# Separate output row buffers in the last phase (`phase_back3`), with reloads and stores of the residual rows synchronised apart

A Trainium2 kernel in raw Bass, reviewed for correctness before it was run.

## The reference

~~~python
import numpy as np
import jax
import jax.numpy as jnp
def _softmax(x, axis=-1):
    return jax.nn.softmax(x, axis=axis)
def _gelu(x):
    return jax.nn.gelu(x, approximate=True)
def _silu(x):
    return jax.nn.silu(x)
def _sigmoid(x):
    return jax.nn.sigmoid(x)
def _layernorm(x, axis=-1, eps=1e-5):
    m = jnp.mean(x, axis=axis, keepdims=True)
    v = jnp.var(x, axis=axis, keepdims=True)
    return (x - m) / jnp.sqrt(v + eps)
def _scatter_add(tgt, idx, src, axis=0):
    return tgt.at[idx].add(src)
def _segment_sum(src, seg, n):
    return jax.ops.segment_sum(src, seg, n)
kernel_name = 'mk_conv_preact_d4_conv_nhwc32_ff3963'
def setup_inputs(seed: int = 0):
    np.random.seed(seed)
    _w = jnp.asarray
    def _rec_inputs():
        import jax
        import jax.numpy as jnp
        _gk = jax.random.key(seed)
        x = 7.22e-05 + 1 * jax.random.normal(jax.random.fold_in(_gk, 1), (64, 64, 64, 32), jnp.float32)
        return x
    x = _rec_inputs()
    def _L0_conv_setup():
        import jax, jax.numpy as jnp
        import numpy as np
        D = H = W = 64
        C_IN = 32
        C_OUT = 32
        M1 = M2 = M3 = 16
        key = jax.random.key(seed)
        ks = jax.random.split(key, 9)
        scale = 1.0 / (C_IN * C_OUT)
        wshape = (C_IN, C_OUT, M1, M2, M3)
        u = lambda k: jax.random.uniform(k, wshape, minval=-scale, maxval=scale, dtype=jnp.float32)
        return {'x': jax.random.normal(ks[0], (D, H, W, C_IN), dtype=jnp.float32), 'w1r': u(ks[1]), 'w1i': u(ks[2]), 'w2r': u(ks[3]), 'w2i': u(ks[4]), 'w3r': u(ks[5]), 'w3i': u(ks[6]), 'w4r': u(ks[7]), 'w4i': u(ks[8])}
    _L0_conv_all = _L0_conv_setup()
    _L0_conv_in = {k: v for k, v in _L0_conv_all.items() if k in ('w1r', 'w1i', 'w2r', 'w2i', 'w3r', 'w3i', 'w4r', 'w4i', )}
    del _L0_conv_all
    def _L1_conv_setup():
        import jax, jax.numpy as jnp
        import numpy as np
        GRID_SIZE = 5
        SPLINE_ORDER = 3
        GRID_RANGE = (-1.0, 1.0)
        NUM_BASIS = GRID_SIZE + SPLINE_ORDER
        def _spline_bases(x, grid, spline_order):
            xg = x[..., None]
            bases = ((xg >= grid[:-1]) & (xg < grid[1:])).astype(x.dtype)
            for k in range(1, spline_order + 1):
                left = (xg - grid[:-(k + 1)]) / (grid[k:-1] - grid[:-(k + 1)]) * bases[..., :-1]
                right = (grid[k + 1:] - xg) / (grid[k + 1:] - grid[1:-k]) * bases[..., 1:]
                bases = left + right
            return bases
        key = jax.random.key(seed)
        k1, k2 = jax.random.split(key)
        x = jax.random.normal(k1, (16, 256, 256, 32), dtype=jnp.float32)
        bound = GRID_RANGE[1] - GRID_RANGE[0]
        grid = jnp.linspace(GRID_RANGE[0] - SPLINE_ORDER * bound / GRID_SIZE, GRID_RANGE[1] + SPLINE_ORDER * bound / GRID_SIZE, GRID_SIZE + 2 * SPLINE_ORDER + 1).astype(jnp.float32)
        W = jax.random.normal(k2, (32, NUM_BASIS), dtype=jnp.float32) * 0.1
        return {'x': x, 'grid': grid, 'W': W}
    _L1_conv_all = _L1_conv_setup()
    _L1_conv_in = {k: v for k, v in _L1_conv_all.items() if k in ('grid', 'W', )}
    del _L1_conv_all
    def _L2_conv_setup():
        import jax, jax.numpy as jnp
        from jax import lax
        import numpy as np
        @jax.custom_vjp
        def ste_sign(x):
            return jnp.where(x >= 0, 1.0, -1.0).astype(x.dtype)
        def _ste_fwd(x):
            return (ste_sign(x), x)
        def _ste_bwd(x, g):
            return (g * (jnp.abs(x) <= 1.0).astype(g.dtype),)
        ste_sign.defvjp(_ste_fwd, _ste_bwd)
        key = jax.random.key(seed)
        k1, k2 = jax.random.split(key)
        B, H, Wd, Cin = (16, 256, 256, 32)
        M, kh, kw, Cout = (4, 3, 3, 32)
        x = jax.random.normal(k1, (B, H, Wd, Cin), dtype=jnp.float32)
        W = jax.random.normal(k2, (M, kh, kw, Cin, Cout), dtype=jnp.float32)
        b = jnp.zeros((M, Cout), dtype=jnp.float32)
        return {'x': x, 'W': W, 'b': b}
    _L2_conv_all = _L2_conv_setup()
    _L2_conv_in = {k: v for k, v in _L2_conv_all.items() if k in ('W', 'b', )}
    del _L2_conv_all
    def _L3_conv_setup():
        import jax, jax.numpy as jnp
        import numpy as np
        B, H, Wd, C = (8, 512, 512, 32)
        MODES = 32
        key = jax.random.key(seed)
        k1, k2 = jax.random.split(key)
        x = jax.random.normal(k1, (B, H, Wd, C), dtype=jnp.float32)
        scale = (2.0 / (C + C)) ** 0.5
        W = jax.random.normal(k2, (MODES, MODES, C, C), dtype=jnp.float32) * scale
        return {'x': x, 'W': W}
    _L3_conv_all = _L3_conv_setup()
    _L3_conv_in = {k: v for k, v in _L3_conv_all.items() if k in ('W', )}
    del _L3_conv_all
    return {
        "x": x,
        "L0_conv_w1r": _L0_conv_in["w1r"],
        "L0_conv_w1i": _L0_conv_in["w1i"],
        "L0_conv_w2r": _L0_conv_in["w2r"],
        "L0_conv_w2i": _L0_conv_in["w2i"],
        "L0_conv_w3r": _L0_conv_in["w3r"],
        "L0_conv_w3i": _L0_conv_in["w3i"],
        "L0_conv_w4r": _L0_conv_in["w4r"],
        "L0_conv_w4i": _L0_conv_in["w4i"],
        "L1_conv_grid": _L1_conv_in["grid"],
        "L1_conv_W": _L1_conv_in["W"],
        "L2_conv_W": _L2_conv_in["W"],
        "L2_conv_b": _L2_conv_in["b"],
        "L3_conv_W": _L3_conv_in["W"],
    }
def reference(x, L0_conv_w1r, L0_conv_w1i, L0_conv_w2r, L0_conv_w2i, L0_conv_w3r, L0_conv_w3i, L0_conv_w4r, L0_conv_w4i, L1_conv_grid, L1_conv_W, L2_conv_W, L2_conv_b, L3_conv_W):
    import jax
    import jax.numpy as jnp
    def _L0_conv_ref(x, w1r, w1i, w2r, w2i, w3r, w3i, w4r, w4i):
        import jax, jax.numpy as jnp
        import numpy as np
        D = H = W = 64
        C_IN = 32
        C_OUT = 32
        M1 = M2 = M3 = 16
        d, h, w, c = x.shape
        fft_d, fft_h, fft_w = (2 * d - 1, 2 * h - 1, 2 * w - 1)
        X = jnp.fft.rfftn(x, s=(fft_d, fft_h, fft_w), axes=(0, 1, 2), norm='ortho')
        freq_d, freq_h, freq_w = (X.shape[0], X.shape[1], X.shape[2])
        w1 = w1r + 1j * w1i
        w2 = w2r + 1j * w2i
        w3 = w3r + 1j * w3i
        w4 = w4r + 1j * w4i
        m1 = min(w1r.shape[2], (freq_d + 1) // 2)
        m2 = min(w1r.shape[3], (freq_h + 1) // 2)
        m3 = min(w1r.shape[4], freq_w)
        w1s = w1[:, :, :m1, :m2, :m3]
        w2s = w2[:, :, :m1, :m2, :m3]
        w3s = w3[:, :, :m1, :m2, :m3]
        w4s = w4[:, :, :m1, :m2, :m3]
        oc1 = jnp.einsum('dhwi,iodhw->dhwo', X[:m1, :m2, :m3, :], w1s)
        oc2 = jnp.einsum('dhwi,iodhw->dhwo', X[:m1, -m2:, :m3, :], w2s)
        oc3 = jnp.einsum('dhwi,iodhw->dhwo', X[-m1:, :m2, :m3, :], w3s)
        oc4 = jnp.einsum('dhwi,iodhw->dhwo', X[-m1:, -m2:, :m3, :], w4s)
        out_ft = jnp.zeros((freq_d, freq_h, freq_w, w1r.shape[1]), dtype=jnp.complex64)
        out_ft = out_ft.at[:m1, :m2, :m3, :].set(oc1)
        out_ft = out_ft.at[:m1, -m2:, :m3, :].set(oc2)
        out_ft = out_ft.at[-m1:, :m2, :m3, :].set(oc3)
        out_ft = out_ft.at[-m1:, -m2:, :m3, :].set(oc4)
        y = jnp.fft.irfftn(out_ft, s=(fft_d, fft_h, fft_w), axes=(0, 1, 2), norm='ortho')
        return y[:d, :h, :w, :]
    def _L1_conv_ref(x, grid, W):
        import jax, jax.numpy as jnp
        import numpy as np
        GRID_SIZE = 5
        SPLINE_ORDER = 3
        GRID_RANGE = (-1.0, 1.0)
        NUM_BASIS = GRID_SIZE + SPLINE_ORDER
        def _spline_bases(x, grid, spline_order):
            xg = x[..., None]
            bases = ((xg >= grid[:-1]) & (xg < grid[1:])).astype(x.dtype)
            for k in range(1, spline_order + 1):
                left = (xg - grid[:-(k + 1)]) / (grid[k:-1] - grid[:-(k + 1)]) * bases[..., :-1]
                right = (grid[k + 1:] - xg) / (grid[k + 1:] - grid[1:-k]) * bases[..., 1:]
                bases = left + right
            return bases
        bases = _spline_bases(x, grid, SPLINE_ORDER)
        return jnp.einsum('...ck,ck->...c', bases, W)
    def _L2_conv_ref(x, W, b):
        import jax, jax.numpy as jnp
        from jax import lax
        import numpy as np
        @jax.custom_vjp
        def ste_sign(x):
            return jnp.where(x >= 0, 1.0, -1.0).astype(x.dtype)
        def _ste_fwd(x):
            return (ste_sign(x), x)
        def _ste_bwd(x, g):
            return (g * (jnp.abs(x) <= 1.0).astype(g.dtype),)
        ste_sign.defvjp(_ste_fwd, _ste_bwd)
        xq = ste_sign(x)
        wq = ste_sign(W)
        w_sum = wq.sum(axis=0)
        y = lax.conv_general_dilated(xq, w_sum, window_strides=(1, 1), padding='SAME', dimension_numbers=('NHWC', 'HWIO', 'NHWC'))
        return y + b.sum(axis=0)
    def _L3_conv_ref(x, W):
        import jax, jax.numpy as jnp
        import numpy as np
        B, H, Wd, C = (8, 512, 512, 32)
        MODES = 32
        modes = W.shape[0]
        h, w = (x.shape[1], x.shape[2])
        xf = jnp.fft.rfft2(x, axes=(1, 2))
        low = xf[:, :modes, :modes, :]
        out_low = jnp.einsum('bxyc,xycd->bxyd', low, W.astype(xf.dtype))
        out_f = jnp.pad(out_low, ((0, 0), (0, xf.shape[1] - modes), (0, xf.shape[2] - modes), (0, 0)))
        return jnp.fft.irfft2(out_f, s=(h, w), axes=(1, 2))
    def _gn(v, G=16, eps=1e-5):
        B_, H_, W_, C_ = v.shape
        g = v.reshape(B_, H_, W_, G, C_ // G)
        m = jnp.mean(g, axis=(1, 2, 4), keepdims=True)
        s = jnp.var(g, axis=(1, 2, 4), keepdims=True)
        return ((g - m) / jnp.sqrt(s + eps)).reshape(v.shape)
    def _ln_c(v, eps=1e-6):
        m = jnp.mean(v, axis=-1, keepdims=True)
        s = jnp.var(v, axis=-1, keepdims=True)
        return (v - m) / jnp.sqrt(s + eps)
    def _ln_t(v, eps=1e-5):
        m = jnp.mean(v, axis=-1, keepdims=True)
        s = jnp.var(v, axis=-1, keepdims=True)
        return (v - m) / jnp.sqrt(s + eps)
    def _to_tokens(v):
        B_, H_, W_, C_ = v.shape
        return v.reshape(B_, H_ * W_, C_)
    def _from_tokens(t, like):
        return t.reshape(like.shape)
    x = x + _L0_conv_ref(_gn(x), L0_conv_w1r, L0_conv_w1i, L0_conv_w2r, L0_conv_w2i, L0_conv_w3r, L0_conv_w3i, L0_conv_w4r, L0_conv_w4i)
    x = x + _L1_conv_ref(_gn(x), L1_conv_grid, L1_conv_W)
    x = x + _L2_conv_ref(_gn(x), L2_conv_W, L2_conv_b)
    x = x + _L3_conv_ref(_gn(x), L3_conv_W)
    return x
_drawn_inputs = setup_inputs
def setup_inputs(seed=0):
    import zlib
    import numpy as np
    out = dict(_drawn_inputs(seed))
    spreads = {'L2_conv_b': (0.0, 0.8)}
    factors = {'L0_conv_w1r': 19.075,
     'L0_conv_w1i': 19.951,
     'L0_conv_w2r': 19.535,
     'L0_conv_w2i': 7.508,
     'L0_conv_w3r': 7.283,
     'L0_conv_w3i': 19.463,
     'L0_conv_w4r': 19.106,
     'L0_conv_w4i': 19.271,
     'L3_conv_W': 2.73}
    for name, (base, spread) in spreads.items():
        noise = np.random.default_rng([zlib.crc32(name.encode()), seed]).standard_normal(out[name].shape)
        drawn = base * np.exp(spread * noise) if base else spread * noise
        out[name] = jnp.asarray(drawn.astype(out[name].dtype))
    for name, factor in factors.items():
        out[name] = (out[name] * factor).astype(out[name].dtype)
    return out
~~~

## The kernel before

This version passed the check below.

Parts that the change does not touch are left out, as marked.

~~~python
from contextlib import ExitStack
import concourse.bass as bass
from concourse import mybir
F32 = mybir.dt.float32
BF16 = mybir.dt.bfloat16
ALU = mybir.AluOpType
ACT = mybir.ActivationFunctionType
AX_X = mybir.AxisListType.X
D = H = W = 64
C = 32
G = 16
PAIR = 2
NP = D // PAIR
M = 16
KH = 2 * M
KW = M
M3 = 32
KNOTS, BASES, ORDER = 12, 8, 3
MID = 5
EPS = 1e-5
ROW = W * C
def later(i):
# ... lines 23 to 31 left out
class Places:
    def __init__(self, nc, ctx, tag):
        self.nc, self.ctx, self.tag = nc, ctx, tag
    def sb(self, name, shape, dt=F32):
        return self.ctx.enter_context(self.nc.sbuf_tensor(f"{self.tag}_{name}", shape, dt))
    def ps(self, name, cols=512):
        return self.ctx.enter_context(self.nc.psum_tensor(f"{self.tag}_{name}", [128, cols], F32))
    def sem(self, name):
        return self.ctx.enter_context(self.nc.semaphore(f"{self.tag}_{name}"))
# ... lines 41 to 74 left out
def row_stats_start(dve, st, i, x):
    xg = x.rearrange("p (w g c) -> p g w c", g=G, c=2)
    for g in range(G):
        ins = dve.bn_stats(st.bn[:, g, :], xg[:, g])
    ins.then_inc(st.s_bn, 1)
    dve.wait_ge(st.s_bn, i + 1)
# ... lines 81 to 93 left out
def row_stats_end(dve, st, i, p):
    dve.wait_ge(st.s_pv, i + 1)
    dve.tensor_reduce(st.vr[:, :, :], st.pv.rearrange("p (d g c) -> p d g c", d=PAIR, c=2), AX_X,
                      ALU.add).then_inc(st.s_vr, 1)
    if later(i):
        dve.wait_ge(st.s_rstd, i - 1)
    dve.wait_ge(st.s_vr, i + 1)
# ... lines 101 to 113 left out
def phase_forward(nc, x, consts, spectra_dram):
    with ExitStack() as ctx:
        pl = Places(nc, ctx, "A")
        X = [pl.sb(f"x{p}", [128, ROW]) for p in range(2)]
        XN = [pl.sb(f"xn{p}", [128, ROW]) for p in range(2)]
        hw = [pl.sb(f"rows{p}", [128, 4 * 512]) for p in range(2)]
        Z = [pl.sb(f"z{p}", [128, PAIR, KH, 8]) for p in range(2)]
# ... lines 121 to 136 left out
        def _(sp):
            for dst, name in ((fh, "fh0"), (fw, "fw0"), (st.avg, "avg"), (st.var, "var")):
                sp.dma_start(dst[:], consts[name]).then_inc(s_const, 16)
            def load(i, p, j):
                if later(i):
                    sp.wait_ge(st.s_xn, i - 1)
                sp.dma_start(X[p][:, :], xv[i]).then_inc(x_in[p], 16)
            steps(sp, NP, load)
        @block.scalar
        def _(act):
            def step(i, p, j):
                for b in range(4):
                    act.wait_ge(s_h, 4 * i + b + 1)
                    if b == 0 and later(i):
                        act.wait_ge(s_w, i - 1)
                    act.activation(hw[p][:, b * 512:(b + 1) * 512], P_h[b][:, :], ACT.Copy).then_inc(s_rows, 1)
# ... lines 153 to 162 left out
        def _(pool):
            pool.memset(st.mhalf[:, :, :], -0.5).then_inc(st.s_mh, 1)
            pool.wait_ge(st.s_mh, 1)
            def root(i, p, j):
                if later(i):
                    pool.wait_ge(s_z, 2 * (i - 1))
                row_stats_root(pool, st, i, p)
            steps(pool, NP, root)
        @block.vector
        def _(dve):
            def stats(i, p, j):
                dve.wait_ge(x_in[p], 16 * (j + 1))
                row_stats_start(dve, st, i, X[p][:, :])
                row_stats_middle(dve, st, i)
                if later(i):
                    dve.wait_ge(s_h, 4 * (i - 1))
                dve.wait_ge(st.s_mu, i + 1)
                center(dve, st, st.mu[:, :], X[p][:, :], XN[p][:, :])
                row_stats_end(dve, st, i, p)
            def step(i, p, j):
# ... lines 183 to 185 left out
                dve.wait_ge(st.s_rstd, i + 1)
                if later(i):
                    dve.wait_ge(z_out[p], 64 * j)
                for half in range(2):
# ... lines 190 to 199 left out
        def _(pe):
            pe.wait_ge(s_const, 64)
            def step(i, p, j):
# ... lines 203 to 213 left out
                pe.wait_ge(s_rows, 4 * i + 4)
                if later(i):
                    pe.wait_ge(s_z, 2 * (i - 1))
                hv = hw[p][:, :].rearrange("p (g r n) -> p r g n", g=G, r=2)
# ... lines 218 to 227 left out
def phase_depth(nc, consts, spectra_dram, weights, modes_dram, images_dram):
    with ExitStack() as outer:
        S = outer.enter_context(nc.sbuf_tensor("B_modes", [128, 32, 512], F32))
        plo = Places(nc, outer, "B")
        WT = [plo.sb(f"w{p}", [128, C, M * M]) for p in range(2)]
# ... lines 233 to 244 left out
        with ExitStack() as ctx:
            pl = Places(nc, ctx, "B1")
            D1 = pl.sb("d1", [128, 4, KW, 256])
            T = [pl.sb(f"t{p}", [128, KH, C]) for p in range(2)]
            fd = pl.sb("fd", [128, 4, 32])
            P = [[pl.ps(f"p{p}{hh}") for hh in range(2)] for p in range(2)]
# ... lines 251 to 255 left out
            def lay_out(copy, eng, c2, i, p, j):
                if later(i):
                    eng.wait_ge(s_f, 2 * (i - 1))
                src = D1[:].rearrange("q (a c) k (h g) -> q c k a h g", c=2, g=8)[:, c2]
# ... lines 260 to 295 left out
            def _(pe):
                pe.wait_ge(s_in, 80)
                def step(i, p, j):
                    for c2 in range(2):
                        pe.wait_ge(s_t[c2], i + 1)
                    for kh in range(KH):
                        hh, m2 = divmod(kh, M)
                        if m2 == 0 and later(i):
                            pe.wait_ge(s_s[hh], i - 1)
                        for rows in range(4):
# ... lines 306 to 311 left out
        with ExitStack() as ctx:
            pl = Places(nc, ctx, "B2")
            SZ = [pl.sb(f"sz{p}", [128, 32, 32]) for p in range(2)]
            cross = pl.sb("cross", [128, 64 * C])
            R = [pl.sb(f"r{p}", [128, 8 * C]) for p in range(2)]
            diag = pl.sb("diag", [128, 8])
            P = [pl.ps(f"p{p}", 4 * 512) for p in range(2)]
# ... lines 319 to 326 left out
            TILES = 32
# ... lines 328 to 338 left out
            def _(sp):
                sp.dma_start(diag[:], consts["diag8"]).then_inc(s_const, 16)
                def load(i, p, j, corner, m1):
                    if later(i):
                        sp.wait_ge(s_mm, i - 1)
                        load_weights(sp, p, corner, m1)
                tiles(sp, load)
            @block.scalar
            def _(act):
                act.wait_ge(s_zero, 2)
                def step(i, p, j, corner, m1):
                    if later(i):
                        act.wait_ge(s_mm, i - 1)
                    t = i
# ... lines 353 to 379 left out
            def _(pe):
                pe.wait_ge(s_zero, 2)
                def step(i, p, j):
                    pe.wait_ge(s_sz, 2 * i + 2)
                    pe.wait_ge(w_in[p], 64 * (j + 1))
                    if later(i):
                        pe.wait_ge(s_cross, i - 1)
                    wv = WT[p][:].rearrange("q o (m b a) -> q m a o b", m=M, a=2)
# ... lines 388 to 396 left out
            def _(dve):
                dve.wait_ge(s_const, 16)
                def step(i, p, j):
# ... lines 400 to 405 left out
                    dve.wait_ge(s_cross, i + 1)
                    if later(i):
                        dve.wait_ge(r_out[p], 16 * j)
                    dve.tensor_reduce(R[p][:], cross[:].rearrange("q (n b) -> q n b", b=8), AX_X,
                                      ALU.add).then_inc(s_r, 1)
                steps(dve, TILES, step)
    with ExitStack() as ctx:
# ... lines 413 to 415 left out
        P = [pl.ps(f"p{k}") for k in range(4)]
        Y = [pl.sb(f"y{k}", [128, 512]) for k in range(4)]
# ... lines 418 to 453 left out
def phase_images(nc, x, consts, params, images_dram, x3_dram, spectra3_dram):
    with ExitStack() as ctx:
        pl = Places(nc, ctx, "C")
        grid, spline_w, conv_w, conv_b = params
        KG = KNOTS // 4
        X = [pl.sb(f"x{p}", [128, ROW]) for p in range(2)]
        IM = [pl.sb(f"im{p}", [64, PAIR, 512]) for p in range(2)]
        AI = pl.sb("ai", [128, 4, 2, 128])
        XT = [pl.sb(f"xt{p}", [128, 16, 128]) for p in range(2)]
        TN = pl.sb("tn", [128, ROW])
        TT = pl.sb("tt", [128, 4, 4, 512])
        WK = [pl.sb(f"wk{b}", [128, ROW]) for b in range(3)]
        QK = [pl.sb(f"qk{b}", [128, ROW]) for b in range(4)]
        SG = pl.sb("sg", [128, 16, (H + 2) * PAIR], BF16)
        X3 = [pl.sb(f"x3{p}", [128, ROW]) for p in range(2)]
        XN3 = pl.sb("xn3", [128, ROW])
        hw = pl.sb("rows", [128, 4 * 512])
        Z = [pl.sb(f"z{p}", [128, G, PAIR * M3]) for p in range(2)]
# ... lines 472 to 478 left out
        WC = pl.sb("wc", [128, 3, 6, C], BF16)
        BT = pl.sb("bt", [128, C])
# ... lines 481 to 488 left out
        CW = pl.sb("cw", [128, KG, C])
        f0 = pl.sb("f0", [128, 1])
        BR = pl.sb("br", [128, 16 * C], BF16)
# ... lines 492 to 494 left out
        PA = pl.ps("pa", 4 * 512)
        PB = [pl.ps(f"pb{k}") for k in range(2)]
        PF = pl.ps("pf")
# ... lines 498 to 566 left out
        TILES = 4 * KG
        POOL = (1, 4, 7, 10)
# ... lines 569 to 585 left out
        def _(sp):
# ... lines 587 to 589 left out
            def load(i, p, j):
                if later(i):
                    sp.wait_ge(ring, turn_use(i - 2, 3)[2])
                sp.dma_start(X[p][:, :], xv[i]).then_inc(x_in[p], 16)
# ... lines 594 to 623 left out
            def step(i, p, j):
# ... lines 625 to 628 left out
                if not last(i):
                    clamped(i, 0)
                if later(i):
                    store_z(i - 2, p, j)
                if not last(i):
# ... lines 634 to 642 left out
        def _(pool):
# ... lines 644 to 661 left out
            def back(i, p, j):
# ... lines 663 to 665 left out
                center(pool, st, st.mu[:, :], X3[p][:, :], XN3[:, :])
                if later(i):
                    k, before, use = back_use(i - 2, 5)
                    pool.wait_ge(free[k], before + 1)
# ... lines 670 to 681 left out
        def _(act):
# ... lines 683 to 690 left out
            def turned(i, p, j):
                for b in range(4):
                    k, before, use = turn_use(i, b)
                    act.wait_ge(ring, use)
                    if b == 0 and later(i):
                        act.wait_ge(s_t, 4 * (i - 1))
                        act.wait_ge(s_sg, 2 * (i - 1))
# ... lines 698 to 710 left out
            def after_conv(i, p, j, banks):
                if later(i) and banks[0] == 0:
                    act.wait_ge(x3_out[p], 16 * j)
                    act.wait_ge(st.s_xn, i - 1)
# ... lines 715 to 730 left out
            def step(i, p, j):
                for n in range(TILES):
# ... lines 733 to 735 left out
                    if n == 5 and not first(i):
                        after_conv(i - 1, 1 - p, j - 1 + p, (0, 1, 2, 3))
                    if n == 6 and later(i):
                        rows3(i - 2)
                    if n == 8 and not end(i):
# ... lines 741 to 746 left out
        def _(dve):
# ... lines 748 to 809 left out
            def add_x1(i, p, j):
                dve.wait_ge(s_y, i + 1)
                dve.wait_ge(x_in[p], 16 * (j + 1))
                xg = X[p][:, :].rearrange("q (w o g) -> q g w o", o=8, g=4)
                dve.tensor_tensor(xg, PA[:, :].rearrange("q (g w o) -> q g w o", g=4, o=8), xg,
                                  ALU.add).then_inc(s_x1, 1)
            def normalise(i, p, j):
# ... lines 817 to 854 left out
            def spectra(i, p, j):
                if later(i):
                    dve.wait_ge(z_out[p], 64 * j)
                dve.wait_ge(st.s_rstd, i + 1)
# ... lines 859 to 898 left out
            def step(i, p, j):
# ... lines 900 to 905 left out
                for n in range(TILES):
# ... lines 907 to 920 left out
                    if n == 4 and not last(i):
                        variance1(i + 1)
                    if n == 6 and later(i):
                        spectra(i - 2, p, j - 1)
                    if n == 5 and not last(i):
# ... lines 926 to 943 left out
        def _(pe):
# ... lines 945 to 964 left out
                        pe.wait_ge(s_x1, i)
                for g in banks:
                    if not isinstance(i, int) or i >= 3:
                        pe.wait_ge(s_x3, 4 * (i - 3) + g + 1)
                    for ri in range(2):
                        ins = pe.matmul(PA[:, g * 512:g * 512 + 512], AI[:, g, ri], gw[:, ri],
                                        start=(ri == 0), stop=(ri == 1))
                if banks[-1] == 3:
                    ins.then_inc(s_y, 1)
            def turn(i, p, j):
                pe.wait_ge(s_x1, i + 1)
                for b in range(4):
                    k, before, use = turn_use(i, b)
                    if not (isinstance(before, int) and before == 0):
                        pe.wait_ge(free[k], before)
                    for n in range(4):
                        at = (4 * b + n) * 128
                        ins = pe.transpose(PB[k][:, n * 128:n * 128 + 128], X[p][:, at:at + 128], ident[:, :])
                    ins.then_inc(ring, 1)
            def mean1_tensor(i):
                pe.wait_ge(s_ms1, i + 1)
                pe.matmul(pm1, gavg[:, :], ms1[:], start=True, stop=True).then_inc(s_pm1, 1)
            def variance1_tensor(i):
                pe.wait_ge(s_sv1, i + 1)
                pe.matmul(pv1, gsum[:, :], sv1[:].rearrange("q d n -> q (d n)"), start=True, stop=True).then_inc(s_pv1, 1)
            def conv(i, banks):
                if banks[0] == 0:
                    pe.wait_ge(s_sg, 2 * i + 2)
                for b in banks:
                    lo = b * 512
                    for blk in range(max(4 * b - 1, 0), min(4 * b + 5, 16)):
                        c0 = max((4 * blk - 1) * C, lo)
                        c1 = min((4 * blk + 5) * C, lo + 512)
                        off = (4 * blk - 1) * C
                        for dh in range(3):
                            ins = pe.matmul(PA[:, c0:c1], SG[:, blk, PAIR * dh:PAIR * dh + 128],
                                            WC[:, dh].rearrange("q w c -> q (w c)")[:, c0 - off:c1 - off],
                                            start=False, stop=False, skip_group_check=True)
                    pe.matmul(PA[:, lo:lo + 512], ones[:, :], BR[:, :], start=False, stop=True,
                              skip_group_check=True).then_inc(s_cv, 1)
            def forward3(i):
                pe.wait_ge(st.s_xn, i + 1)
                for l in range(4):
                    k, before, use = back_use(i, l)
                    pe.wait_ge(free[k], before)
                    for n in range(4):
                        at = (4 * l + n) * 128
                        ins = pe.matmul(PB[k][:, n * 128:n * 128 + 128], XN3[:, at:at + 128], fh[:, :],
                                        start=True, stop=True)
                    ins.then_inc(ring, 1)
            def forward3_w(i):
                for l in range(2):
                    k, before, use = back_use(i, 4 + l)
                    pe.wait_ge(free[k], before)
                    for m in range(2):
                        kk, bb, uu = back_use(i, 2 * l + m)
                        pe.wait_ge(free[kk], bb + 1)
                    hv = hw[:].rearrange("q (g r n) -> q r g n", g=G, r=2)
                    for ri in range(2):
                        ins = pe.matmul(PB[k][:, :], fw[:, ri], hv[:, ri, l * 8:l * 8 + 8],
                                        start=(ri == 0), stop=(ri == 1))
                    ins.then_inc(ring, 1)
            def turn_back(i, p, b):
                pe.wait_ge(s_x2, 8 * i + 2 * b + 2)
                pe.wait_ge(s_x1, NP if end(i) else i + 3)
                for n in range(4):
                    at = (4 * b + n) * 128
                    ins = pe.matmul(PA[:, at:at + 128], XT[p][:, 4 * b + n], ident[:, :],
                                    start=(n == 0), stop=False, skip_group_check=True)
                ins.then_inc(s_t, 1)
            def add_up(i, n):
                g = n % KG
                cube_made(pe, i, n)
                if g == 0 and (n > 0 or not first(i)):
                    pe.wait_ge(s_x2, 8 * i + 2 * (n // KG))
                for w4 in range(4):
                    ins = pe.matmul(PF[w4 * C:w4 * C + C, :], CW[:, g], QK[n % 4][:, w4 * 512:w4 * 512 + 512],
                                    start=(g == 0), stop=(g == KG - 1), tile_position=(0, w4 * C))
                ins.then_inc(s_sum, 1)
            def mean2_tensor(i):
                pe.wait_ge(s_x2, 8 * i + 8)
                pe.matmul(pm2, gsum[:, :], sum2[:].rearrange("q b d -> q (b d)"), start=True, stop=True).then_inc(s_pm2, 1)
            back0(0, 0, 0)
            back0_w(0, (0, 1, 2, 3))
            turn(0, 0, 0)
            mean1_tensor(0)
            variance1_tensor(0)
            back0(1, 1, 0)
            back0_w(1, (0, 1, 2, 3))
            def step(i, p, j):
                q, jf = 1 - p, j + p
                if not first(i):
                    mean2_tensor(i - 1)
                    turn_back(i - 1, q, 3)
                for n in range(TILES):
                    add_up(i, n)
                    if n == 0 and not last(i):
                        turn(i + 1, q, jf)
                    if n in (0, 1) and not first(i):
                        conv(i - 1, (2 * n, 2 * n + 1))
                    if n == 1 and not last(i):
                        mean1_tensor(i + 1)
                    if n == 2 and not last(i):
                        variance1_tensor(i + 1)
                    if n == 3 and later(i):
                        forward3(i - 2)
                    if n == 5 and later(i):
                        forward3_w(i - 2)
                    if n == 5 and not end(i):
                        back0(i + 2, p, j + 1)
                    if n == 8 and not first(i):
                        row_mean_tensor(pe, st, i - 1)
                    if n in (7, 8) and not end(i):
                        back0_w(i + 2, (0, 1) if n == 7 else (2, 3))
                    if n in (10, 11):
                        for b in {10: (0, 1), 11: (2,)}[n]:
                            turn_back(i, p, b)
                    if n == 9 and not first(i):
                        row_variance_tensor(pe, st, i - 1)
            steps(pe, NP, step)
            mean2_tensor(NP - 1)
            forward3(NP - 2)
            forward3_w(NP - 2)
            turn_back(NP - 1, 1, 3)
            conv(NP - 1, (0, 1, 2, 3))
            row_mean_tensor(pe, st, NP - 1)
            row_variance_tensor(pe, st, NP - 1)
            forward3(NP - 1)
            forward3_w(NP - 1)
def phase_modes3(nc, consts, conv_w, spectra3_dram, mixed_dram):
    with ExitStack() as ctx:
        pl = Places(nc, ctx, "D")
        XD = [pl.sb(f"x{p}", [128, 2 * D, M3]) for p in range(2)]
        WB = [pl.sb(f"w{p}", [128, M3, 4, C]) for p in range(2)]
        GS = [pl.sb(f"g{p}", [128, M3, 128]) for p in range(2)]
        P = [pl.ps(f"p{b}") for b in range(8)]
        s_zero = pl.sem("zero")
        x_in = [pl.sem(f"x_in{p}") for p in range(2)]
        w_in = [pl.sem(f"w_in{p}") for p in range(2)]
        g_out = [pl.sem(f"g_out{p}") for p in range(2)]
        s_mm = pl.sem("mm")
        s_g = [pl.sem(f"g{e}") for e in range(2)]
        TURNS = M3 // 4
        xv = spectra3_dram.rearrange("(t k) g c r f -> t (k g c) r f", k=4)
        wv = conv_w.rearrange("h (t k) c o -> t k c h o", k=4)
        block = ctx.enter_context(nc.Block())
        def copy_out(eng, copy, share):
            def step(i, p, j):
                if later(i):
                    eng.wait_ge(g_out[p], 16 * j)
                for b in range(share, 8, 2):
                    eng.wait_ge(s_mm, 8 * i + b + 1)
                    copy(GS[p][:, 4 * b:4 * b + 4].rearrange("q h n -> q (h n)"), P[b][:, :]).then_inc(s_g[share], 1)
            steps(eng, TURNS, step)
        @block.sync
        def _(sp):
            sp.wait_ge(s_zero, 2)
            def load(i, p, j):
                if later(i):
                    sp.wait_ge(s_mm, 8 * (i - 1))
                sp.dma_start(XD[p][:].rearrange("q (r d) h -> q r (d h)", r=2), xv[i]).then_inc(x_in[p], 16)
                for k in range(4):
                    sp.dma_start(WB[p][k * C:k * C + C, :, k, :], wv[i, k]).then_inc(w_in[p], 16)
            steps(sp, TURNS, load)
        @block.gpsimd
        def _(pool):
            for p in range(2):
                pool.memset(WB[p][:], 0.0).then_inc(s_zero, 1)
            dst = mixed_dram.rearrange("r d h (t n) -> t (r d) h n", n=128)
            def store(i, p, j):
                for e in range(2):
                    pool.wait_ge(s_g[e], 4 * i + 4)
                pool.dma_start(dst[i], GS[p][:]).then_inc(g_out[p], 16)
            steps(pool, TURNS, store)
            for p in range(2):
                pool.wait_ge(g_out[p], 16 * (TURNS // 2))
        @block.vector
        def _(dve):
            copy_out(dve, lambda d, s: dve.tensor_copy(d, s), 0)
        @block.scalar
        def _(act):
            copy_out(act, lambda d, s: act.activation(d, s, ACT.Copy), 1)
        @block.tensor
        def _(pe):
            def step(i, p, j):
                pe.wait_ge(x_in[p], 16 * (j + 1))
                pe.wait_ge(w_in[p], 64 * (j + 1))
                for h in range(M3):
                    b = h // 4
                    if h % 4 == 0 and not (isinstance(i, int) and i == 0):
                        pe.wait_ge(s_g[b % 2], 4 * (i - 1) + b // 2 + 1)
                    ins = pe.matmul(P[b][:, h % 4 * 128:h % 4 * 128 + 128], XD[p][:, :, h],
                                    WB[p][:, h].rearrange("q k o -> q (k o)"), start=True, stop=True)
                    if h % 4 == 3:
                        ins.then_inc(s_mm, 1)
            steps(pe, TURNS, step)
def phase_back3(nc, consts, mixed_dram, x3_dram, out):
    with ExitStack() as ctx:
        pl = Places(nc, ctx, "E")
        X = [pl.sb(f"x{p}", [128, ROW]) for p in range(2)]
        IM = [pl.sb(f"im{p}", [64, PAIR, M3 * C]) for p in range(2)]
        AI = [pl.sb(f"ai{p}", [128, 8, 2, 128]) for p in range(2)]
        gh = pl.sb("gh", [64, 128])
        gw = pl.sb("gw", [128, 2, 256])
        PR = [pl.ps(f"pr{b}") for b in range(4)]
        PY = [pl.ps(f"py{b}") for b in range(4)]
        s_const = pl.sem("const")
        x_in = [pl.sem(f"x_in{p}") for p in range(2)]
        im_in = [pl.sem(f"im_in{p}") for p in range(2)]
        o_out = [pl.sem(f"o_out{p}") for p in range(2)]
        s_r = pl.sem("r")
        s_ai = pl.sem("ai")
        s_y = pl.sem("y")
        s_o = pl.sem("o")
        xv = x3_dram.rearrange("(n d) h f -> n h d f", d=PAIR)
        ov = out.rearrange("(n d) h w c -> n h d (w c)", d=PAIR)
        block = ctx.enter_context(nc.Block())
        @block.sync
        def _(sp):
            sp.dma_start(gh[:], consts["gh3"]).then_inc(s_const, 16)
            sp.dma_start(gw[:], consts["gw3"]).then_inc(s_const, 16)
            def load(i, p, j):
                if later(i):
                    sp.wait_ge(s_r, 4 * (i - 1))
                for ri in range(2):
                    sp.dma_start(IM[p][ri * 32:ri * 32 + 32],
                                 mixed_dram[ri, bass.ds(i * PAIR, PAIR)].rearrange("d k f -> k d f")).then_inc(im_in[p], 16)
                if later(i):
                    sp.wait_ge(o_out[p], 16 * j)
                sp.dma_start(X[p][:, :], xv[i]).then_inc(x_in[p], 16)
            steps(sp, NP, load)
        @block.scalar
        def _(act):
            def step(i, p, j):
                for b in range(4):
                    act.wait_ge(s_r, 4 * i + b + 1)
                    if b == 0 and later(i):
                        act.wait_ge(s_y, 4 * (i - 1))
                    act.activation(AI[p][:, 2 * b:2 * b + 2].rearrange("q g r n -> q (g r n)"), PR[b][:, :],
                                   ACT.Copy).then_inc(s_ai, 1)
            steps(act, NP, step)
        @block.gpsimd
        def _(pool):
            def store(i, p, j):
                pool.wait_ge(s_o, 4 * i + 4)
                pool.dma_start(ov[i], X[p][:, :]).then_inc(o_out[p], 16)
            steps(pool, NP, store)
            for p in range(2):
                pool.wait_ge(o_out[p], 16 * (NP // 2))
        @block.vector
        def _(dve):
            def step(i, p, j):
                dve.wait_ge(x_in[p], 16 * (j + 1))
                xg = X[p][:, :].rearrange("q (w o g) -> q g w o", o=4, g=8)
                for b in range(4):
                    dve.wait_ge(s_y, 4 * i + b + 1)
                    dve.tensor_tensor(xg[:, 2 * b:2 * b + 2], PY[b][:, :].rearrange("q (g w o) -> q g w o", g=2, o=4),
                                      xg[:, 2 * b:2 * b + 2], ALU.add).then_inc(s_o, 1)
            steps(dve, NP, step)
        @block.tensor
        def _(pe):
            pe.wait_ge(s_const, 32)
            def rows(i, p, j):
                pe.wait_ge(im_in[p], 32 * (j + 1))
                for b in range(4):
                    if not (isinstance(i, int) and i == 0):
                        pe.wait_ge(s_ai, 4 * (i - 1) + b + 1)
                    bank = PR[b][:, :].rearrange("q (g r h d) -> q g d r h", g=2, r=2, d=PAIR)
                    for g in range(2):
                        for d2 in range(PAIR):
                            ins = pe.matmul(bank[:, g, d2], IM[p][:, d2, 2 * b + g::8], gh[:, :],
                                            start=True, stop=True)
                    ins.then_inc(s_r, 1)
            def cols(i, p, j):
                for b in range(4):
                    pe.wait_ge(s_ai, 4 * i + b + 1)
                    if not (isinstance(i, int) and i == 0):
                        pe.wait_ge(s_o, 4 * (i - 1) + b + 1)
                    for g in range(2):
                        for ri in range(2):
                            ins = pe.matmul(PY[b][:, g * 256:g * 256 + 256], AI[p][:, 2 * b + g, ri], gw[:, ri],
                                            start=(ri == 0), stop=(ri == 1))
                    ins.then_inc(s_y, 1)
            def step(i, p, j):
                if not (isinstance(i, int) and i == NP - 1):
                    rows(i + 1, 1 - p, j + p)
                cols(i, p, j)
            rows(0, 0, 0)
            steps(pe, NP, step)
def tables():
    import numpy as np
    kd = np.r_[0:M, -M:0]
    n = np.arange(D)
    full = 2 * D - 1
    two, sc = np.eye(2), 1.0 / full ** 1.5
    def cis(k, n, period):
        a = 2 * np.pi * np.outer(k, n) / period
        return np.cos(a), np.sin(a)
    def forward_rows(cos, sin, scale=1.0):
        return scale * np.einsum("de,rkh->hdrek", two, np.stack([cos, -sin])).reshape(128, -1)
    def inverse_rows(cos, sin):
        return np.block([[cos, sin], [-sin, cos]])
    c, s = cis(kd, n, full)
    out = {"fh0": forward_rows(c, s, sc), "gh0": inverse_rows(c, s), "ed0": inverse_rows(c, s)}
    fre = np.concatenate([c.T, s.T])
    fim = np.concatenate([-s.T, c.T])
    roles = np.stack([np.stack([fre, fim], -1), np.stack([-fim, fre], -1)], 1)
    roles = roles.reshape(128, 2, 2, 2, 8, 2).transpose(0, 1, 3, 2, 4, 5)
    out["fd0"] = roles.reshape(128, 128)
    cw, sw = cis(np.arange(KW), n, full)
    out["fw0"] = np.stack([
        np.einsum("ce,rkw->cwrek", two, np.stack([cw, -sw])).reshape(128, 64),
        np.einsum("ce,rkw->cwrek", two, np.stack([sw, cw])).reshape(128, 64)], 1)
    weight = np.where(np.arange(KW) == 0, 1.0, 2.0)[:, None] * sc
    out["gw0"] = np.stack([np.einsum("kw,oq->kowq", weight * t, np.eye(8)).reshape(128, 512)
                           for t in (cw, -sw)], 1)
    k3 = np.arange(M3)
    c3, s3 = cis(k3, n, H)
    out["fh3"] = forward_rows(c3, s3)
    out["gh3"] = inverse_rows(c3, s3)
    out["fw3"] = np.stack([
        np.einsum("ce,rkw->cwerk", two, np.stack([c3, -s3])).reshape(128, 128),
        np.einsum("ce,rkw->cwerk", two, np.stack([s3, c3])).reshape(128, 128)], 1)
    weight = np.where(k3 == 0, 1.0, 2.0)[:, None] / (H * W)
    out["gw3"] = np.stack([np.einsum("kw,oq->kowq", weight * t, np.eye(4)).reshape(128, 256)
                           for t in (c3, -s3)], 1)
    image = np.kron(np.ones((64, 64)), np.eye(2))
    out["avg"] = image / 128
    out["var"] = np.stack([np.repeat((np.arange(128) % 2 == d)[:, None], 128, 1) / (H * W * 2.0)
                           for d in range(2)], 1)
    group = (np.arange(128) % 32) // 2
    same = (group[:, None] == group[None, :]).astype(float)
    out["gavg"] = same / 32
    out["gsum"] = same / (H * W * 2.0)
    out["ident"] = np.eye(128)
    out["diag8"] = (np.arange(128)[:, None] % 8 == np.arange(8)[None, :]).astype(float)
    return {k: np.ascontiguousarray(v, dtype=np.float32) for k, v in out.items()}
def build(nc, args, consts, out):
    def scratch(name, shape):
        return nc.dram_tensor(name, shape, F32).ap()
    spectra = scratch("spectra", [2, D, 2, 32, 256])
    modes = scratch("modes", [32, 128, 256])
    images = scratch("images", [2, D, KH, KW * C])
    x3 = scratch("x3", [D, H, ROW])
    spectra3 = scratch("spectra3", [M3, G, 2, 2, D * M3])
    mixed = scratch("mixed", [2, D, M3, M3 * C])
    weights = [(args[f"L0_conv_w{n}r"], args[f"L0_conv_w{n}i"]) for n in range(1, 5)]
    params = (args["L1_conv_grid"], args["L1_conv_W"], args["L2_conv_W"], args["L2_conv_b"])
    phase_forward(nc, args["x"], consts, spectra)
    phase_depth(nc, consts, spectra, weights, modes, images)
    phase_images(nc, args["x"], consts, params, images, x3, spectra3)
    phase_modes3(nc, consts, args["L3_conv_W"], spectra3, mixed)
    phase_back3(nc, consts, mixed, x3, out)
_INS = ["x"] + [f"L0_conv_w{n}{part}" for n in range(1, 5) for part in "ri"] + [
    "L1_conv_grid", "L1_conv_W", "L2_conv_W", "L2_conv_b", "L3_conv_W"]
def kernel(**inputs):
    import numpy as np
    import concourse.bacc as bacc
    from concourse.bass_utils import run_bass_kernel_spmd
    nc = bacc.Bacc("TRN2", target_bir_lowering=False, num_devices=1)
    arrays, args, consts = {}, {}, {}
    for name in _INS:
        arrays[f"in_{name}"] = np.ascontiguousarray(inputs[name])
        args[name] = nc.dram_tensor(f"in_{name}", arrays[f"in_{name}"].shape, F32, kind="ExternalInput").ap()
    for name, table in tables().items():
        arrays[f"table_{name}"] = table
        consts[name] = nc.dram_tensor(f"table_{name}", table.shape, F32, kind="ExternalInput").ap()
    out = nc.dram_tensor("out_y", (D, H, W, C), F32, kind="ExternalOutput").ap()
    build(nc, args, consts, out)
    r = run_bass_kernel_spmd(nc, [arrays], core_ids=[0])
    return r.results[0]["out_y"]
~~~

## The change

The last phase adds the inverse-transformed image to the residual rows and stores the sum. Until now the sum was formed in place in `X`, so the next load into a buffer had to wait until its store had left. The change writes the sum into a second pair of buffers, `O`, and stores from there. The load of `X` then waits only for the addition that last read it, and the addition waits for the store that last used its `O` buffer, so input loads overlap output stores.

~~~diff
--- before.py
+++ after.py
@@ -1161,8 +1161,9 @@
 def phase_back3(nc, consts, mixed_dram, x3_dram, out):
     with ExitStack() as ctx:
         pl = Places(nc, ctx, "E")
         X = [pl.sb(f"x{p}", [128, ROW]) for p in range(2)]
+        O = [pl.sb(f"o{p}", [128, ROW]) for p in range(2)]
         IM = [pl.sb(f"im{p}", [64, PAIR, M3 * C]) for p in range(2)]
         AI = [pl.sb(f"ai{p}", [128, 8, 2, 128]) for p in range(2)]
         gh = pl.sb("gh", [64, 128])
         gw = pl.sb("gw", [128, 2, 256])
@@ -1189,9 +1190,9 @@
                 for ri in range(2):
                     sp.dma_start(IM[p][ri * 32:ri * 32 + 32],
                                  mixed_dram[ri, bass.ds(i * PAIR, PAIR)].rearrange("d k f -> k d f")).then_inc(im_in[p], 16)
                 if later(i):
-                    sp.wait_ge(o_out[p], 16 * j)
+                    sp.wait_ge(s_o, 4 * (i - 1))
                 sp.dma_start(X[p][:, :], xv[i]).then_inc(x_in[p], 16)
             steps(sp, NP, load)
         @block.scalar
         def _(act):
@@ -1206,20 +1207,23 @@
         @block.gpsimd
         def _(pool):
             def store(i, p, j):
                 pool.wait_ge(s_o, 4 * i + 4)
-                pool.dma_start(ov[i], X[p][:, :]).then_inc(o_out[p], 16)
+                pool.dma_start(ov[i], O[p][:, :]).then_inc(o_out[p], 16)
             steps(pool, NP, store)
             for p in range(2):
                 pool.wait_ge(o_out[p], 16 * (NP // 2))
         @block.vector
         def _(dve):
             def step(i, p, j):
                 dve.wait_ge(x_in[p], 16 * (j + 1))
+                if later(i):
+                    dve.wait_ge(o_out[p], 16 * j)
                 xg = X[p][:, :].rearrange("q (w o g) -> q g w o", o=4, g=8)
+                og = O[p][:, :].rearrange("q (w o g) -> q g w o", o=4, g=8)
                 for b in range(4):
                     dve.wait_ge(s_y, 4 * i + b + 1)
-                    dve.tensor_tensor(xg[:, 2 * b:2 * b + 2], PY[b][:, :].rearrange("q (g w o) -> q g w o", g=2, o=4),
+                    dve.tensor_tensor(og[:, 2 * b:2 * b + 2], PY[b][:, :].rearrange("q (g w o) -> q g w o", g=2, o=4),
                                       xg[:, 2 * b:2 * b + 2], ALU.add).then_inc(s_o, 1)
             steps(dve, NP, step)
         @block.tensor
         def _(pe):
~~~

## The check

The check is the build for the chip, then a run in the instruction-level simulator with its race detector on. The run must end, and the outputs must be finite and agree with the reference within bounds. The ways it can end:

A. it passes
B. a data race: two accesses to the same memory (SBUF, PSUM or DRAM) that nothing orders, a PSUM bank conflict among them
C. a semaphore race: a wait that different increments can meet, or an increment or clear that is not ordered with a wait and can change what the wait sees
D. deadlock or hang: instructions wait on each other for ever, whether the build finds the cycle, the simulator stops, or the run times out
E. NaN or inf turns up in an output or on the way
F. wrong values: finite, but they differ from the reference by more than the check allows
G. a read of memory that was never written or still holds another tile's data, or an access out of bounds
H. the build refuses the kernel: no space, an operand or instruction that the hardware rules do not allow, or a check of the builder such as low-precision accumulation
I. the chip stops the program with an error

## The review, before the run

The change is confined to `phase_back3`, which runs NP = 32 trips. `x_in[p], 16 * (j + 1)` shows that i = 2j + p. The bodies of `later` and `steps` are not shown. Their use in code that already passed implies that `later(i)` is false only for trips 0 and 1.

**X, reload against reader.** SP overwrites `X[p]` at trip i, and the last reader is the DVE addition of trip i-2.
- The new wait is `sp.wait_ge(s_o, 4 * (i - 1))`. DVE adds four to `s_o` per trip, so after trip i-2 it holds 4(i-1), which is exact.
- At i = 2 the wait is 4, all of trip 0. At i = 31 it is 120, trips 0 to 29.
- Only DVE increments `s_o`, in order, so no other increment can meet the wait.
- The store no longer reads `X`, so dropping SP's wait on `o_out` is sound.

**O, rewrite against store.** DVE writes `O[p]` at trip i while the store of trip i-2 may still be reading it.
- The new `dve.wait_ge(o_out[p], 16 * j)` comes before the first addition. By then j stores have been issued on this parity, so 16j means that all have finished.
- At i = 2 it is 16. At i = 31 it is 240. Pool's closing wait is 256, which is 16 stores.
- This pair deserves the least trust, because it is the only guard on the rewrite of the new buffer. The count holds.

**O, store against writer.** `pool.wait_ge(s_o, 4 * i + 4)` requires all four additions. They write `og[:, 2 * b:2 * b + 2]` for b = 0..3, which covers all eight values of g and so all 2048 columns. Nothing unwritten reaches `out`.

**Two DMAs on one semaphore.** The Trainium skill's DMA page warns that two transfers in flight on one semaphore make partial counts ambiguous.
- For `x_in[p]`, load i needs the DVE addition of trip i-2, which itself waited for load i-2.
- For `o_out[p]`, store i needs DVE trip i, which waited for store i-2.
- So each has at most one transfer in flight.

**Deadlock.** SP at trip i waits for DVE trip i-2.
- That trip needs `x_in` from SP trip i-2, and `cols(i-2)`. PE issues `cols(i-2)` after `rows(i-1)`, which needs `IM` from SP trip i-1. SP has issued both.
- DVE at trip i waits for store i-2, which needs only DVE trip i-2.
- ACT trails PE as before. There is no cycle.

**PSUM.** PE still waits `s_o, 4 * (i - 1) + b + 1` before it rewrites `PY[b]`. The increment is still attached to the addition that reads that bank. `PR` and `AI` are untouched.

**Space and reuse across phases.** X, O, IM and AI take 16 KiB each per partition, and the two tables take 2.5 KiB. The total is about 66.5 KiB, far below the limit on the skill's SBUF page.
- The larger footprint may overlay `GS` of the previous phase. Pool waits for every `g_out` there before its block ends.
- E's `X` and `mixed_dram` already depended on a barrier between blocks in the version that passed.

**Operands and names.** `og` has the same rearrangement as `xg`, so the output pattern is the old one with another base. The addition has one PSUM input and one SBUF input. `E_o0` and `E_o1` are new tensor names. The dynamic wait expressions have forms already used in this phase.

**Numerics.** The operands and the fp32 addition are the same, and only the destination differs.

Every suspicion is closed by a line of code. The remaining doubt lies in the hidden helpers.

A 95%, B 2%, C 0.7%, D 0.7%, E 0.2%, F 0.5%, G 0.3%, H 0.5%, I 0.1%

Forecast: A

## The result

The version passed the check.

## Which parts matter

Each of these was run through the same check:

- the change without its part at lines 1193 to 1193 (from `sp.wait_ge(o_out[p], 16 * j)`) of the kernel before: passed the check
- the change without its part at lines 1210 to 1210 (from `pool.dma_start(ov[i], X[p][:, :]).then_inc(o_out[p], 16)`) of the kernel before: failed with a data race ("RaceCondition: Single-core race (core 0) / WRITE(E_x0) without proper synchronization with prior op READ(E_x0) that updates E_o_out0 to 16, but this WRITE only waited on E_o_out0 >= 0. Both are SDMA packets (numbered per (queue, engine) ring, over the whole run, in the order their producers registered them): prior is packets on SWDGE queue 0 (qPoolDynamic) engines 0,1,2,3,4,5,6,7,8,9,10,11,12,13,14,15 (#18 on engine 0); current is packets on HWDGE queue of SP (qSPDynamicHW) engines 0,1,2,3,4,5,6,7,8,9,10,11,12,13,14,15 (#1558 on engine 0): different DMA ")
- the change without its part at lines 1218 to 1221 (from `xg = X[p][:, :].rearrange("q (w o g) -> q g w o", o=4, g=8)`) of the kernel before: read memory that it had not written, or went out of bounds ("RuntimeError: Attempt to read data for sbuf tensor E_o0 (id: 137) accessed memory that's potentially conflicting with /   - D_x1 (line 36, ")

## Why

The change replaces an in-place sum with a second buffer, so one chain of reuse becomes two. Each needs a guard.

**`X`, next load against the addition that reads it.** SP waits `sp.wait_ge(s_o, 4 * (i - 1))`.
- DVE adds four to `s_o` per trip, so this value is reached exactly when trip i-2 has finished. At i = 2 it is 4, and at i = 31 it is 120.
- The run that kept the old `sp.wait_ge(o_out[p], 16 * j)` here also passed. That wait is only stricter, because a store starts after `pool.wait_ge(s_o, 4 * i + 4)`. A finished store of trip i-2 therefore implies finished additions of that trip.
- So this part frees the load earlier, and correctness does not need it. A smaller count such as `4 * (i - 2)` would be 0 at i = 2 and would let the load overwrite rows still to be added (not run).

**The store's source.** The shorter SP wait is sound only because the store now reads `O[p]`.
- With the store still on `X[p]`, the run failed with a race: "WRITE(E_x0) without proper synchronization with prior op READ(E_x0) that updates E_o_out0 to 16, but this WRITE only waited on E_o_out0 >= 0".
- The count 16 on `E_o_out0` is the first store on parity 0, which is trip 0. The first load to overwrite `X[0]` is that of trip 2, which waits for `s_o` (and earlier for `s_r`) but not for `o_out`.

**The addition's destination.** The store sends all of `O[p]`, and the only writer is the addition into `og[:, 2 * b:2 * b + 2]`, for b = 0 to 3. Four pairs cover the eight values of g.
- With the lines from 1218 on left as they were, the sum stayed in `X`, and nothing wrote `O`. The run stopped because the read of `E_o0` was "potentially conflicting with" an older tensor, `D_x1`.
- So the new destination and the new store source must come together.

**`O`, rewrite against the store in flight.** DVE waits `dve.wait_ge(o_out[p], 16 * j)`.
- At i = 2j + p, at most j stores on that parity can have been issued, so 16j means that all j are done.
- While SP held the old `o_out` wait, DVE would have had this order through `x_in` as well. With SP's wait moved to `s_o`, DVE's own wait is the only guard. Without it, a race on `O` is expected (not run on its own).

**Memory of the phase before.** By the tool message, `E_o0` lies on bytes that `D_x1` had. In `phase_modes3` the last stores need `s_g`, which needs `s_mm`, which needs the last matmuls that read `XD`. Pool waits for every `g_out` before its block ends. The other engines then rely on the block's end to order them. That code is not shown, but the pass supports it.

**What stays open.** The printed line range does not say for certain whether the inserted DVE wait was removed along with lines 1218 to 1221. No run isolates that wait. No run shows timings, so whether the overlap saves time is not settled.

## On a chip

No chip run is shown, so both the result on hardware and any gain in speed stay open. On the ordering, the Trainium skill's DMA page states that data has landed only once the full completion count of 16 has arrived. The `x_in` and `o_out` waits use multiples of 16 with at most one transfer in flight on each semaphore, so nothing in the code points to a difference there.

## The review in hindsight

The forecast was right. The deciding step was to treat `X` and `O` as two separate reuse chains and to count each one: "after trip i-2 it holds 4(i-1), which is exact" for the load, and 16 per store on each parity for the addition.

The remark "The store no longer reads `X`, so dropping SP's wait on `o_out` is sound" is what the second run confirms from the other side. With the store left on `X`, exactly that pair raced. The coverage check, "all eight values of g", matches the third run, where an unwritten `O` was caught.

There is one small gap, though the remark on `GS` itself is not wrong. For memory shared with the previous phase, the review named only `GS`, while the tool message places `E_o0` on `D_x1`. `XD` holds 16 KiB per buffer and comes first in its phase, and two `X` buffers of 8 KiB come before `O`. In-order placement from the same base would put `O` on the second `XD` buffer. The waits that close `GS` also close `D_x1`, because the last store follows the last matmul, so the conclusion holds.

## What to carry to other kernels

When an in-place result is moved to its own buffer, redraw both chains: the input buffer is free after its last reader, and the output buffer is free after its store. The producer's destination and the store's source must move together, and the input's wait could be relaxed here only with both moved. With the wait relaxed, moving only one of the two gave a race in one run here and a read of unwritten memory in another. A wait that is merely stricter than needed can leave the result right, as the run with the old load wait shows, but in another kernel check that it closes no cycle of waits. Before relaxing one, check whether it was also ordering something else indirectly.
